# A change to a kernel

A Trainium2 kernel in raw Bass. Each change is traced through the code before it is run; then its result is given, and at the end why.

## The inputs

From the reference program:

~~~python
kernel_name = 'mk_vit_tower_d1_tok_img1024_r4_246456'
~~~

The reference program's inputs, by name, type and shape:

~~~text
x: float32 [64, 96, 96, 3]
L0_tok_W_proj: float32 [256, 768]
L0_tok_b_proj: float32 [256]
L0_tok_pos_emb: float32 [36, 256]
L0_attn_Wq: float32 [256, 1024]
L0_attn_Wk: float32 [256, 1024]
L0_attn_Wv: float32 [256, 1024]
L0_attn_Wb: float32 [256, 8]
L0_attn_Wa: float32 [256, 8]
L0_attn_Wo: float32 [1024, 256]
L0_attn_ln1_w: float32 [256]
L0_attn_ln1_b: float32 [256]
L0_attn_ln2_w: float32 [256]
L0_attn_ln2_b: float32 [256]
L0_attn_W1: float32 [256, 1024]
L0_attn_b1: float32 [1024]
L0_attn_W2: float32 [1024, 256]
L0_attn_b2: float32 [256]
L0_ffn_norm_w: float32 [256]
L0_ffn_router_w: float32 [256, 8]
L0_ffn_w1: float32 [8, 256, 512]
L0_ffn_w3: float32 [8, 256, 512]
L0_ffn_w2: float32 [8, 512, 256]
~~~

## The kernel

This version passes the check below. Parts that the changes do not touch are left out, as marked.

~~~python
from contextlib import ExitStack
import concourse.bass as bass
from concourse import mybir
ALU = mybir.AluOpType
ACT = mybir.ActivationFunctionType
F32 = mybir.dt.float32
F16 = mybir.dt.float16
U32 = mybir.dt.uint32
U16 = mybir.dt.uint16
AX_X = mybir.AxisListType.X
IMAGES = 64
SEQ = 36
D = 256
# ... lines 14 to 16 left out
E, FE = 8, 512
# ... lines 18 to 23 left out
KD = D // 128
RU = 6
RT = RU * TPU
# ... lines 27 to 34 left out
WS = 64.0
OS = 16.0
WCOLS = KD * H * DK
WALL = 6 * WCOLS
RP = 512
QK_PIECES, REST_PIECES = 2 * WCOLS // RP, 4 * WCOLS // RP
QS = 256.0
PIECES = 24
EARLY_PIECES = 18
EB = 5
PIECE = 3 * E * KD * FE // PIECES
ONE = 1
DMA_SEMAPHORES = ("gathered", "scattered", "back", "stored", "out_stored", "small_stored", "w_stored", "w_loaded", "x_loaded", "e_loaded", "e_stored", "tables", "w_raw", "n_stored", "h_stored", "n_loaded", "h_loaded", "loaded", "r_loaded")
SEMAPHORES = {
    "grams": """qk_ready qk_act qk_hi qk_lo sq_ready sq_used gram_ready gram_taken logits_ready gates_taken norms_taken
        sums inv masks cleared order built solved mixed w_free stored0 stored1 small_stored loaded w_stored
        r_hi r_lo r_loaded0 r_loaded1""".split(),
    "tokens": """x_loaded0 x_loaded1 x_hi x_lo tok_ready tok_taken var_ready root_ready n_ready nt_ready nt_scaled nt_hi nt_lo
        order w_hi w_lo w_loaded0 w_loaded1""".split(),
    "mix": """w_loaded v_ready v_act v_hi v_lo o_ready o_hi o_lo wo_ready x2_taken h_ready n_ready nt_ready nt_scaled nt_hi nt_lo
        a_ready a_act a_hi a_lo y_ready y_taken order var_ready root_ready made
        e_hi e_lo e_loaded0 e_loaded1 e_loaded2 e_loaded3 e_loaded4 e_stored0 e_stored1 e_stored2 e_stored3 e_stored4 rows_ready n_stored0 n_stored1 h_stored""".split(),
    "weights": "p_loaded p_hi p_lo s_loaded s_hi pos_loaded consts made x0_lo".split(),
}
# ... lines 59 to 65 stand in the diff
    def turn(self, base):
        self.base, self.n = base, 0
    def link(self, ins):
        self.n += 1
        ins.then_inc(self.sem, 1)
        self.engine.wait_ge(self.sem, self.base + self.n)
    def behind(self, ins):
        self.n += 1
        ins.then_inc(self.sem, 1)
        self.engine.wait_ge(self.sem, self.base + self.n - 1)
def settle(engine, sem):
    engine.wait_ge(sem, 0)
def passes(hi_a, lo_a, hi_b, lo_b):
    return [(hi_a, hi_b), (lo_a, hi_b), (hi_a, lo_b)]
def route_constants(nc, pool, m, made):
    nc.gpsimd.memset(m.earlier[:], 1.0).then_inc(made, 1)
    nc.gpsimd.memset(m.all_ones[:], 1.0).then_inc(made, 1)
    nc.gpsimd.memset(m.not_first[:], 1.0).then_inc(made, 1)
    nc.gpsimd.memset(m.ones_row[:], 1.0).then_inc(made, 1)
    exact = dict(allow_small_or_imprecise_dtypes=True)
    nc.gpsimd.iota(m.expert_no[:], [[1, E]], base=0, channel_multiplier=0, **exact).then_inc(made, 1)
    nc.gpsimd.iota(m.by128[:], [[128, IMAGES * SEQ // 128]], base=0, channel_multiplier=0, **exact).then_inc(made, 1)
    nc.gpsimd.iota(m.tile_no[:], [[1, SLOT_TILES]], base=0, channel_multiplier=0, **exact).then_inc(made, 1)
# ... lines 89 to 96 left out
def phase_tokens(nc, m):
    with ExitStack() as own:
        def sb(name, shape, dt):
            return own.enter_context(nc.sbuf_tensor("t_" + name, shape, dt))
        (x_loaded0, x_loaded1, x_hi, x_lo, tok_ready, tok_taken, var_ready, root_ready, n_ready, nt_ready, nt_scaled, nt_hi, nt_lo,
         order, w_hi, w_lo, *w_loaded) = m.sems["tokens"]
        p_loaded, p_hi, p_lo, s_loaded, s_hi, pos_loaded, consts, made, x0_lo = m.sems["weights"]
# ... lines 104 to 118 left out
        def _(sp):
# ... lines 120 to 127 left out
            def bring_w(u):
                if u >= 2:
                    sp.wait_ge(w_lo, u - 1)
                sp.dma_start(piece[u % 2][:], m.wqk_in[u]).then_inc(w_loaded[u % 2], 16)
# ... lines 132 to 134 left out
            for dst, src in m.plain[:2]:
                sp.dma_start(dst, src).then_inc(pos_loaded, 16)
            for src, _, _, stage in small:
                sp.dma_start(stage[:], src).then_inc(s_loaded, 16)
            for dst, src in m.plain[2:]:
                sp.dma_start(dst, src).then_inc(consts, 16)
# ... lines 141 to 143 left out
            for phase in ("grams", "mix", "moe"):
                for name, s in zip(SEMAPHORES[phase], m.sems[phase]):
# ... lines 146 to 152 left out
        def _(act):
            def split_x(u):
# ... lines 155 to 157 left out
                nc.scalar.activation(xh[u % 2][:], xin[u % 2][:], ACT.Copy).then_inc(x_hi, 1)
            def weights(u):
                act.wait_ge(w_loaded[u % 2], 16 * (u // 2 + 1))
                nc.scalar.activation(m.wall_hi[:, u * RP:(u + 1) * RP], piece[u % 2][:], ACT.Copy, scale=WS).then_inc(w_hi, 1)
            def split_nt(u):
                if u == 0:
                    act.wait_ge(consts, 16 * (len(m.plain) - 1))
                    nc.scalar.activation(m.norm_ws[:], m.norm_w[:], ACT.Copy, scale=WS)
                    for k in range(KD):
                        nc.scalar.activation(m.router_w[:, k * E:(k + 1) * E], router[:, k * E:(k + 1) * E], ACT.Copy,
                                             scale=m.norm_w[:, k:k + 1])
# ... lines 169 to 171 left out
                for k in range(KD):
                    last = nc.scalar.activation(nts[u % 2][:, k, :], nt_ps[u % 2][:, k, :], ACT.Identity,
                                                scale=m.ln1[:, 0, k:k + 1], bias=m.ln1[:, 1, k:k + 1])
                last.then_inc(nt_scaled, 1)
                act.wait_ge(nt_scaled, u + 1)
                nc.scalar.activation(m.nt_hi[:, u, :, :], nts[u % 2][:], ACT.Copy).then_inc(nt_hi, 1)
            act.wait_ge(p_loaded, 16)
            nc.scalar.activation(m.wp_hi[:], p_stage[:], ACT.Copy, scale=WS).then_inc(p_hi, 1)
# ... lines 180 to 182 left out
            for _, hi, _, stage in small:
                nc.scalar.activation(hi[:], stage[:], ACT.Copy, scale=WS).then_inc(s_hi, 1)
            weights(0)
            for u in range(UNITS):
# ... lines 187 to 190 left out
                if u + 1 < UNITS:
                    weights(u + 1)
# ... lines 193 to 267 left out
        def _(dve):
            chain = Chain(dve, order)
            chain.turn(0)
            def norms(u):
# ... lines 272 to 274 left out
                nc.vector.scalar_tensor_tensor(m.h[:, u, :], tok_ps[p], 1.0 / WS, m.pos[:], ALU.mult, ALU.add).then_inc(tok_taken, 1)
# ... lines 276 to 293 left out
                if u + 1 < UNITS:
                    weights(u + 1)
# ... lines 296 to 305 left out
            def weights(u):
                dve.wait_ge(w_hi, u + 1)
                nc.vector.scalar_tensor_tensor(m.wall_lo[:, u * RP:(u + 1) * RP], piece[u % 2][:], WS, m.wall_hi[:, u * RP:(u + 1) * RP],
                                               ALU.mult, ALU.subtract).then_inc(w_lo, 1)
            dve.wait_ge(p_hi, 1)
            nc.vector.scalar_tensor_tensor(m.wp_lo[:], p_stage[:], WS, m.wp_hi[:], ALU.mult, ALU.subtract).then_inc(p_lo, 1)
# ... lines 312 to 318 left out
            for _, hi, lo, stage in small:
                nc.vector.scalar_tensor_tensor(lo[:], stage[:], WS, hi[:], ALU.mult, ALU.subtract)
            weights(0)
# ... lines 322 to 325 left out
def phase_attend(nc, m):
    (qk_ready, qk_act, qk_hi, qk_lo, sq_ready, sq_used, gram_ready, gram_taken, logits_ready, gates_taken,
     norms_taken, sums, inv, masks, cleared, order, built, solved, mixed, w_free, stored0, stored1, small_stored, loaded, w_stored, r_hi, r_lo, *r_loaded) = m.sems["grams"]
    (w_loaded, v_ready, v_act, v_hi, v_lo, o_ready, o_hi, o_lo, wo_ready, x2_taken, h_ready, n_ready, nt_ready, nt_scaled, nt_hi, nt_lo,
     a_ready, a_act, a_hi, a_lo, y_ready, y_taken, mix_order, var_ready, root_ready, made, e_hi, e_lo, *e_sems) = m.sems["mix"]
# ... lines 331 to 333 left out
    m.n_loaded, m.n_stored, m.h_stored = m.sems["moe"][-2], n_stored1, h_stored
    m.roots_per_turn = 2
    stored = [stored0, stored1]
    with ExitStack() as own:
        def sb(name, shape, dt):
            return own.enter_context(nc.sbuf_tensor("g_" + name, shape, dt))
# ... lines 340 to 380 left out
        e_raw = [whole(gram)[:, 0:PIECE], whole(gram)[:, PIECE:2 * PIECE]] + [whole(q)[:, 0:PIECE] for q in square]
        early_hi, early_lo = (t[:, 0:4].rearrange("p u k t -> p (u k t)") for t in (m.nt_hi, m.nt_lo))
        v_cols = len(GROUPS) * 1024
        e_half = ([whole(w_out)[:, c * PIECE:(c + 1) * PIECE] for c in range(2)] + [w[:, v_cols:v_cols + PIECE] for w in m.wqk]
                  + [t[:, c * PIECE:(c + 1) * PIECE] for t in (early_hi, early_lo) for c in range(2)]
                  + [m.wp_lo[:, 0:PIECE], whole(gram).bitcast(F16)[:, 4 * PIECE:5 * PIECE]])
        e_high, e_low = e_half[0::2], e_half[1::2]
        EARLY_WIDE = 4
        EARLY_UNITS = EARLY_WIDE * RU_ROWS // UT + 1
        E_UNITS = {5: (0, 5, 6), 6: (6, 11, 13), 7: (13, EARLY_PIECES, EARLY_PIECES)}
# ... lines 391 to 398 left out
        def _(pe):
# ... lines 400 to 438 left out
            def values(u, t0, t1):
                for t in range(t0, t1):
# ... lines 441 to 454 left out
            def mix(u):
                pe.wait_ge(w_loaded, 128 * u + 128)
# ... lines 457 to 570 left out
        def _(act):
            def take(u, h):
# ... lines 573 to 575 left out
                nc.scalar.activation(gsb[h // 4][:, h % 4, :, :].rearrange("p c n -> p (c n)"),
                                     m.ps[:, 4 + h % 2, 0:PAIRS * 72], ACT.Copy).then_inc(gram_taken, 1)
            def head(u, h):
# ... lines 579 to 582 left out
                nc.scalar.activation(qks[p][:], m.ps[:, 2 * p:2 * p + 2, 0:UT], ACT.Silu, scale=1.0 / WS).then_inc(qk_act, 1)
# ... lines 584 to 586 left out
                nc.scalar.activation(m.qk_hi[p][:, 0:2 * UT].rearrange("p (c t) -> p c t", c=2), qks[p][:], ACT.Copy).then_inc(qk_hi, 1)
# ... lines 588 to 594 left out
            def rest(i):
                act.wait_ge(r_loaded[i % 2], 16 * (i // 2 + 1))
                at_col = REST0 + i * RP
                nc.scalar.activation(m.wall_hi[:, at_col:at_col + RP], r_stage[i % 2], ACT.Copy, scale=WS).then_inc(r_hi, 1)
                if 1 <= i < REST_PIECES - 1:
                    bring(i + 1)
            def gates(u):
# ... lines 602 to 604 left out
                nc.scalar.activation(ba_sb[:], m.ps[0:2 * H, 6, 0:UT], ACT.Sigmoid, scale=1.0 / WS).then_inc(gates_taken, 1)
            def values(u, t0, t1):
                for t in range(t0, t1):
# ... lines 608 to 612 left out
                    nc.scalar.activation(vs[half][0:rows, :], m.ps[0:rows, t % BANKS, :], ACT.Silu, scale=1.0 / WS).then_inc(v_act, 1)
# ... lines 614 to 616 left out
                    nc.scalar.activation(v_h[g][0:rows, half * 512:half * 512 + 512], vs[half][0:rows, :], ACT.Copy).then_inc(v_hi, 1)
            def heads(u):
                act.wait_ge(wo_ready, ONE + u)
                for h in range(H):
                    act.wait_ge(o_ready, ONE + u * H + h + 1)
                    nc.scalar.activation(ot_h[:, h, :], m.ps[:, h % BANKS, 0:UT], ACT.Copy, scale=OS / QS).then_inc(o_hi, 1)
            def rows_over(u):
                act.wait_ge(nt_ready, ONE + u + 1)
                act.wait_ge(nt_lo, ONE + u)
                for k in range(KD):
                    last = nc.scalar.activation(nts[:, k, :], nt_ps[:, k, :], ACT.Identity, scale=m.ln2[:, 0, k:k + 1], bias=m.ln2[:, 1, k:k + 1])
# ... lines 628 to 630 left out
                nc.scalar.activation(ht_h[:], nts, ACT.Copy).then_inc(nt_hi, 1)
            def feed(u):
                act.wait_ge(y_ready, ONE + u)
                for f in range(FC):
# ... lines 635 to 638 left out
                    nc.scalar.activation(a_s[f % 2][:], m.ps[:, inner_bank(f), 0:UT], ACT.Gelu, scale=1.0 / WS,
                                         bias=m.b1[:, f:f + 1]).then_inc(a_act, 1)
                    act.wait_ge(a_act, ONE + n + 1)
                    nc.scalar.activation(at_h[:, f, :], a_s[f % 2][:], ACT.Copy).then_inc(a_hi, 1)
# ... lines 643 to 646 left out
            for u in range(UNITS):
# ... lines 648 to 660 left out
                nc.scalar.activation(qn_sb[:], sum_ps, ACT.Copy).then_inc(norms_taken, 1)
# ... lines 662 to 666 left out
            def expert_hi(t):
# ... lines 668 to 670 left out
                if t < 2 * E:
                    for k in range(KD):
                        half = slice(None), slice(k * FE, k * FE + FE)
                        last = nc.scalar.activation(e_high[t % EB][half], e_raw[t % EB][half], ACT.Copy, scale=m.norm_ws[:, k:k + 1])
                else:
                    last = nc.scalar.activation(e_high[t % EB], e_raw[t % EB], ACT.Copy, scale=WS)
# ... lines 677 to 759 left out
        def _(dve):
# ... lines 761 to 770 left out
            def rest(i):
                dve.wait_ge(r_hi, ONE + i + 1)
                at_col = REST0 + i * RP
                nc.vector.scalar_tensor_tensor(m.wall_lo[:, at_col:at_col + RP], r_stage[i % 2], WS, m.wall_hi[:, at_col:at_col + RP],
# ... lines 775 to 878 left out
            def residual(u):
# ... lines 880 to 882 left out
                nc.vector.scalar_tensor_tensor(x2[:], out_ps, 1.0 / (WS * OS), m.n1[:, u, :], ALU.mult, ALU.add).then_inc(x2_taken, 1)
# ... lines 884 to 899 left out
            def rows_done(u):
                dve.wait_ge(h_ready, ONE + 2 * u + 2)
                dve.wait_ge(y_ready, ONE + u + 1)
                nc.vector.scalar_tensor_tensor(m.h[:, u, :], fed_ps, 1.0 / WS, m.h[:, u, :], ALU.mult, ALU.add).then_inc(y_taken, 1)
# ... lines 904 to 925 left out
            def expert_lo(t):
# ... lines 927 to 932 left out
                else:
                    last = nc.vector.scalar_tensor_tensor(e_low[t % EB], e_raw[t % EB], WS, e_high[t % EB], ALU.mult, ALU.subtract)
# ... lines 935 to 976 left out
        def _(sp):
            def store_unit(u):
                sp.wait_ge(gates_taken, ONE + u + 1)
                for c, dst in enumerate([m.beta_d, m.alpha_d]):
                    sp.dma_start(dst[u].rearrange("i h t -> h i t"),
                                 ba_sb[c * H:(c + 1) * H, :].rearrange("h (i t) -> h i t", t=SEQ)).then_inc(small_stored, 16)
                for b in range(2):
                    sp.wait_ge(gram_taken, ONE + u * H + 4 * b + 4)
                    for par in range(2):
                        dst = m.gram_d[u].rearrange("(c par) h s n -> par h s c n", par=2)
                        for hh in range(4):
                            sp.dma_start(dst[par, 4 * b + hh], gsb[b][64 * par:64 * par + SEQ, hh, :, :]).then_inc(stored[b], 16)
# ... lines 989 to 1003 left out
            def load_unit(u):
                sp.wait_ge(o_ready, ONE + H * u)
                for g, (i0, n) in enumerate(GROUPS):
                    for j in range(n):
                        sp.dma_start(m.wbd[g][SEQ * j:SEQ * (j + 1), :, j, :],
                                     m.w_d[u, i0 + j].rearrange("h s n -> s h n")).then_inc(w_loaded, 16)
# ... lines 1010 to 1035 left out
            def expert_in(t):
                if t >= EB:
                    sp.wait_ge(e_lo, ONE + t - EB + 1)
                sp.dma_start(e_raw[t % EB], m.experts[t]).then_inc(e_loaded[t % EB], 16)
            def expert_out(t):
                sp.wait_ge(e_lo, ONE + t + 1)
                sp.dma_start(m.ehi_d[:, t, :], e_high[t % EB]).then_inc(e_stored[t % EB], 16)
                sp.dma_start(m.elo_d[:, t, :], e_low[t % EB]).then_inc(e_stored[t % EB], 16)
# ... lines 1044 to 1046 left out
            for u, (t0, _, t1) in E_UNITS.items():
                for t in range(t0, t1):
                    expert_out(t)
                    if t + EB < EARLY_PIECES:
                        expert_in(t + EB)
                if u + 2 < UNITS:
                    load_unit(u + 2)
                store_rows(u - 2)
            store_rows(UNITS - 2)
            sp.wait_ge(n_stored0, 16 * EARLY_UNITS)
            for w in range(EARLY_WIDE):
                sp.dma_start(spread(m.wide_n[:, w, :]), m.wide_rows(m.n_d)[w]).then_inc(m.n_loaded, 16)
            store_rows(UNITS - 1)
            for p in range(EB):
                sp.wait_ge(e_stored[p], 32 * len(range(p, EARLY_PIECES, EB)))
SLOT_US = 1.9
SOLVE_UNITS = 3
FIRST_CODE = 1024
RMS_EPS = 1e-6
GATE_EPS = 1e-9
SLOT_TILES = (2 * IMAGES * SEQ + E * 127) // 128
ROWS = SLOT_TILES * 128
def phase_moe(nc, m):
    sems = m.sems["moe"]
    with ExitStack() as own:
        def sb(name, shape, dt):
            return own.enter_context(nc.sbuf_tensor("e_" + name, shape, dt))
# ... lines 1074 to 1081 stand in the diff
        wide = [sb(f"wide{i}", [128, TPU * 2 * D], F32) for i in range(2)]
        stage = [w[:, 0:TPU * D].rearrange("p (j d) -> p j d", d=D) for w in wide]
        scratch = [sb(f"scratch{i}", [128, D], F32) for i in range(3)]
        zt = [sb(f"zt{i}", [128, KD, RU_ROWS], F32) for i in range(2)]
        logit, ex = sb("logit", [128, RT, E], F32), sb("ex", [128, RT, E], F32)
        top, index = sb("top", [128, RT, 8], F32), sb("index", [128, RT, 8], U32)
        total, inv, den = sb("total", [128, RT], F32), sb("inv", [128, RT], F32), sb("den", [128, RT], F32)
        score = sb("score", [128, 2, RT], F32)
        pick = sb("pick", [128, RT, 2], F32)
        mask = [sb(f"mask{c}", [128, E, RT], F32) for c in range(2)]
        both = sb("both", [128, E, RT], F32)
        counts, running = sb("counts", [128, E, RT], F32), sb("running", [128, E, RT], F32)
        place, chosen = sb("place", [128, E, RT], F32), sb("chosen", [128, E, RT], F32)
        slot_f, slot_i = sb("slot_f", [128, 2, RT], F32), sb("slot_i", [128, 2, RT], U32)
# ... lines 1096 to 1102 stand in the diff
        table = sb("table", [1, SLOT_TILES], mybir.dt.int32)
        TC = 6
        at_row = [sb(f"at_row{i}", [128, 128, TC], F16) for i in range(2)]
        at_tile = [sb(f"at_tile{i}", [128, SLOT_TILES, TC], F16) for i in range(2)]
        row_tab, tile_tab = sb("row_tab", [128, 128, TC], F16), sb("tile_tab", [128, SLOT_TILES, TC], F16)
        code = sb("code", [128, SLOT_TILES], F16)
        who, empty, goes = sb("who", [128, SLOT_TILES], F32), sb("empty", [128, SLOT_TILES], F32), sb("goes", [128, SLOT_TILES], F32)
        token, target = sb("token", [128, SLOT_TILES], U32), sb("target", [128, SLOT_TILES], U32)
        gate = [sb(f"gate{c}", [128, RT], F32) for c in range(2)]
        raw = sb("raw", [128, 3, PIECE], F32)
        cut = lambda i, n: raw[:].rearrange("p s n -> p (s n)")[:, i:i + n]
        xs = [cut(p * D, D) for p in range(4)]
        xt_h, xt_l = [sb(f"xt_h{p}", [128, D], F16) for p in range(2)], [sb(f"xt_l{p}", [128, D], F16) for p in range(2)]
        si = [cut(4 * D + p * FE, FE) for p in range(2)]
        g = [cut(4 * D + 2 * FE + p * FE, FE) for p in range(2)]
        assert 4 * D + 4 * FE <= 3 * PIECE
        BACKS = 4
        EARLY_WIDE = 4
        assert LATE_PIECES == RU and EARLY_PIECES >= 2 * E
        yb = [w.rearrange("p (j c d) -> p j c d", c=2, d=D) for w in
              [wide[0][:], wide[1][:]] + [cut(i * TPU * 2 * D, TPU * 2 * D)[0:128] for i in range(2)]]
        gt_h, gt_l = sb("gt_h", [128, FE], F16), sb("gt_l", [128, FE], F16)
        ys = [sb(f"ys{p}", [128, D], F32) for p in range(2)]
        Q = SLOT_TILES
        assert Q % 2 == 1
        XT, GT, Y = 4, 5, 6
        log_ps = [m.ps[0:128, 4 + b, 0:TPU * E] for b in range(4)]
        pre_ps, cnt_ps = m.ps[0:128, 5, 0:E * RT], m.ps[0:128, 6, 0:E * RT]
        who_ps = m.ps[:, 7, 0:Q]
        flat = lambda a: a.rearrange("p a b -> p (a b)")
        STEPS = [(c, t) for c in range(2) for t in range(0, RT, TC)]
        total_out = lambda r: m.wide_h if r == LOOPS - 1 else m.wide_n
        zn_rows = m.zn_d.rearrange("(u j p) d -> u p j d", j=TPU, p=128)
        y_rows = m.y_d[0:2 * IMAGES * SEQ, :].rearrange("(u j p c) d -> u p j c d", j=TPU, p=128, c=2)
        per_round = {}
        for sem, count in [(sq_act, RU), (sum_ready, 1), (root_ready, 1), (zn_ready, RU), (zt_ready, RU), (zt_taken, RU),
                           (logit_ready, RU), (logit_out, RU), (shifted, 1), (exp_ready, 1), (picked, 1), (counted, 1),
                           (spread_ready, len(STEPS)), (spread_used, len(STEPS)), (places_ready, 1), (targets_ready, 1), (xt_ready, Q), (xt_hi, Q), (xt_lo, Q),
                           (up1_ready, Q), (up3_ready, Q), (silu_ready, Q), (g_ready, Q), (gt_ready, Q), (gt_hi, Q), (gt_lo, Q),
                           (y_ready, Q), (y_taken, Q), (used, RU), (base_ready, 0)]:
            per_round[sem.name] = (ONE, count)
        for group, count in [(gathered, Q), (scattered, Q), (back, RU), (zn_stored, RU)]:
            for i, sem in enumerate(group):
                per_round[sem.name] = (0, 16 * len(range(i, count, len(group))))
        def since(r):
            return lambda sem: per_round[sem.name][0] + r * per_round[sem.name][1]
        block = own.enter_context(nc.Block())
# ... lines 1150 to 1167 stand in the diff
                        sp.dma_start(spread(m.wide_h[:, w, :]), m.wide_rows(m.h_d)[w]).then_inc(h_loaded, 16)
                for p in range(2):
                    sp.wait_ge(scattered[p], 16 * ((Q + 1 - p) // 2) + stood(scattered[p]))
                for u in range(RU):
                    if u >= BACKS:
                        sp.wait_ge(used, u - BACKS + 1 + stood(used))
                    sp.dma_start(yb[u % BACKS], y_rows[u]).then_inc(back[u % BACKS], 16)
        @block.gpsimd
        def _(pool):
            exact = dict(allow_small_or_imprecise_dtypes=True)
            nc.gpsimd.iota(row_tab[:], [[1, 128], [0, TC]], base=0, channel_multiplier=0, **exact).then_inc(tables, 1)
            nc.gpsimd.iota(tile_tab[:], [[1, Q], [0, TC]], base=0, channel_multiplier=0, **exact).then_inc(tables, 1)
            for r in range(LOOPS):
                stood = since(r)
                pool.wait_ge(sum_ready, 1 + stood(sum_ready))
                nc.gpsimd.tensor_tensor(rms[:], ssv[:], m.minus_half[:, 0:RT], ALU.pow).then_inc(root_ready, 1)
                for b in range(2):
                    pool.wait_ge(zn_stored[b], 16 * RU // 2 + stood(zn_stored[b]))
                pool.wait_ge(places_ready, 1 + stood(places_ready))
                def gather(q):
                    if q >= 4:
                        pool.wait_ge(xt_ready, q - 3 + stood(xt_ready))
                    nc.gpsimd.indirect_dma_start(xs[q % 4][:], None, m.zn_d,
# ... lines 1191 to 1194 left out
                for q in range(Q):
                    if q + 4 < Q:
                        gather(q + 4)
                    pool.wait_ge(y_taken, q + 1 + stood(y_taken))
                    nc.gpsimd.indirect_dma_start(m.y_d, bass.IndirectOffsetOnAxis(ap=target[:, q:q + 1], axis=0),
                                                 ys[q % 2][:], None).then_inc(scattered[q % 2], 16)
                    if r == LOOPS - 1 and q < RU:
                        if q == 0:
                            pool.wait_ge(h_loaded, 16 * RU)
                        nc.gpsimd.tensor_tensor(m.wide_h[:, q, :], m.wide_h[:, q, :], m.wide_n[:, q, :], ALU.add).then_inc(base_ready, 1)
                for p in range(2):
                    pool.wait_ge(scattered[p], 16 * ((Q + 1 - p) // 2) + stood(scattered[p]))
        def expert_loop(engine, body):
            body(0, 0, None, True, True)
            body(1, 1, None, True, True)
            with engine.Fori(1, (Q - 3) // 2) as i:
                body(i * 2, 0, i, True, True)
                body(i * 2 + 1, 1, i, True, True)
            body(Q - 3, 0, (Q - 3) // 2, True, True)
            body(Q - 2, 1, (Q - 3) // 2, False, True)
            body(Q - 1, 0, (Q - 1) // 2, False, False)
        @block.tensor
        def _(pe):
            def turn_over(r, u, b):
# ... lines 1219 to 1225 stand in the diff
                    for j in range(TPU):
                        last = nc.tensor.transpose(m.ps[:, 2 * b + k, j * 128:(j + 1) * 128], m.wide_n[:, u, j * D + k * 128:j * D + (k + 1) * 128],
                                                   m.ident[0:128, 0:128])
                last.then_inc(zt_ready, 1)
            def logits(r, u, b):
                pe.wait_ge(zt_taken, u + (1 + since(r)(zt_taken)))
                if u >= 4:
                    pe.wait_ge(logit_out, u - 3 + since(r)(logit_out))
                for j in range(TPU):
                    for k in range(KD):
                        last = nc.tensor.matmul(log_ps[u % 4][:, j * E:(j + 1) * E], zt[b][:, k, j * 128:(j + 1) * 128],
                                                m.router_w[:, k * E:(k + 1) * E], start=(k == 0), stop=(k == KD - 1))
                last.then_inc(logit_ready, 1)
            def slots(r):
                stood = since(r)
                pe.wait_ge(picked, 1 + stood(picked))
                nc.tensor.matmul(pre_ps, m.earlier[:], flat(both[:]), start=True, stop=True)
                nc.tensor.matmul(cnt_ps, m.all_ones[:], flat(both[:]), start=True, stop=True).then_inc(counted, 1)
                for n, (c, t0) in enumerate(STEPS):
                    pe.wait_ge(spread_ready, n + 1 + stood(spread_ready))
                    for t in range(TC):
                        last = nc.tensor.matmul(who_ps, at_row[n % 2][:, :, t], at_tile[n % 2][:, :, t],
                                                start=(n == 0 and t == 0), stop=(n == len(STEPS) - 1 and t == TC - 1))
                    last.then_inc(spread_used, 1)
            def loop(r):
                stood = since(r)
# ... lines 1252 to 1265 left out
                    for k in range(KD):
                        for x, w in passes(xt_h[p][:, k * 128:(k + 1) * 128], xt_l[p][:, k * 128:(k + 1) * 128], whi, wlo):
                            last = nc.tensor.matmul(m.ps[:, 2 * p + c, :], x, w[:, bass.ds(e * (KD * FE) + k * FE, FE)],
                                                    start=(n == 0), stop=(n == 3 * KD - 1))
                            n += 1
                    last.then_inc((up1_ready, up3_ready)[c], 1)
                def inner_over(q, p):
                    pe.wait_ge(g_ready, q + (1 + stood(g_ready)))
                    pe.wait_ge(gt_hi, q + stood(gt_hi))
                    pe.wait_ge(gt_lo, q + stood(gt_lo))
                    for f in range(FE // 128):
                        last = nc.tensor.transpose(m.ps[:, GT, f * 128:(f + 1) * 128], g[p][:, f * 128:(f + 1) * 128], m.ident[:])
                    last.then_inc(gt_ready, 1)
                def down(q, e):
                    pe.wait_ge(gt_hi, q + (1 + stood(gt_hi)))
                    pe.wait_ge(gt_lo, q + (1 + stood(gt_lo)))
                    pe.wait_ge(y_taken, q + stood(y_taken))
                    n = 0
                    for f in range(FE // 128):
                        for x, w in passes(gt_h[:, f * 128:(f + 1) * 128], gt_l[:, f * 128:(f + 1) * 128], m.e2_hi, m.e2_lo):
                            last = nc.tensor.matmul(m.ps[:, Y, 0:D], x, w[:, bass.ds(e * (FE // 128 * D) + f * D, D)],
                                                    start=(n == 0), stop=(n == 3 * FE // 128 - 1))
                            n += 1
# ... lines 1289 to 1295 stand in the diff
                e0 = expert(0)
                up(0, 0, 0, e0)
                up(0, 0, 1, e0)
                def turn(q, p, e, rows_buf, nth, more_rows, more_up):
                    e_next = expert(q + 1) if more_up else None
                    inner_over(q, p)
                    if more_rows:
                        rows_over(q + 2, rows_buf, nth)
                    if more_up:
                        up(q + 1, 1 - p, 0, e_next)
                        up(q + 1, 1 - p, 1, e_next)
                    down(q, e)
                    return e_next
                assert (Q - 3) % 4 == 0
                with nc.tensor.Fori(0, (Q - 3) // 4) as i:
                    e = expert(i * 4)
                    for r in range(4):
                        e = turn(i * 4 + r, r % 2, e, (r + 2) % 4, i + (r + 2) // 4, True, True)
                e = turn(Q - 3, 0, expert(Q - 3), 2, (Q - 3) // 4, True, True)
                e = turn(Q - 2, 1, e, 0, 0, False, True)
                turn(Q - 1, 0, e, 0, 0, False, False)
            for r in range(LOOPS):
                turn_over(r, 0, 0)
                for u in range(1, RU):
                    turn_over(r, u, u % 2)
                    logits(r, u - 1, (u - 1) % 2)
                logits(r, RU - 1, (RU - 1) % 2)
                slots(r)
                loop(r)
        @block.scalar
        def _(act):
            def turned(r, u):
                act.wait_ge(zt_ready, u + 1 + since(r)(zt_ready))
                if u >= 2:
                    act.wait_ge(logit_ready, u - 1 + since(r)(logit_ready))
                nc.scalar.activation(zt[u % 2][:], m.ps[:, 2 * (u % 2):2 * (u % 2) + 2, 0:RU_ROWS], ACT.Copy).then_inc(zt_taken, 1)
            def logits(r, u):
                act.wait_ge(logit_ready, u + 1 + since(r)(logit_ready))
# ... lines 1334 to 1340 stand in the diff
                    last = nc.scalar.activation(scratch[j][:], m.wide_n[:, u, j * D:(j + 1) * D], ACT.Square, accum_out=ss[:, u * TPU + j:u * TPU + j + 1])
                last.then_inc(sq_act, 1)
            def normed(r, u):
                b = u % 2
                if u >= 2:
                    act.wait_ge(zn_stored[b], 16 * (u // 2) + since(r)(zn_stored[b]))
# ... lines 1347 to 1352 stand in the diff
                    act.wait_ge(xt_ready, q + (1 + stood(xt_ready)))
                    nc.scalar.activation(xt_h[p][:], m.ps[:, XT, 0:D], ACT.Copy).then_inc(xt_hi, 1)
                def gated(q, p):
                    act.wait_ge(up1_ready, q + (1 + stood(up1_ready)))
                    nc.scalar.activation(si[p][:], m.ps[:, 2 * p, :], ACT.Silu, scale=1.0 / WS).then_inc(silu_ready, 1)
                def body(q, p, i, more_rows, more_up):
                    act.wait_ge(gt_ready, q + (1 + stood(gt_ready)))
                    act.wait_ge(y_ready, q + stood(y_ready))
                    nc.scalar.activation(gt_h[:], m.ps[:, GT, :], ACT.Copy).then_inc(gt_hi, 1)
                    if more_rows:
                        act.wait_ge(up3_ready, q + (1 + stood(up3_ready)))
                        rows_in(q + 2, p)
                    if more_up:
                        gated(q + 1, 1 - p)
                rows_in(0, 0)
# ... lines 1368 to 1395 stand in the diff
            for u in range(RU):
                act.wait_ge(used, u + 1 + since(LOOPS - 1)(used))
                act.dma_start(m.out[u], m.wide_h[:, u, :]).then_inc(out_stored, 16)
            act.wait_ge(out_stored, 16 * RU)
        @block.vector
        def _(dve):
            chain = Chain(dve, order)
            chain.turn(ONE)
            def combine(r, u):
                b, z = u % BACKS, total_out(r)
                dve.wait_ge(back[b], 16 * (u // BACKS + 1) + since(r)(back[b]))
                for c in range(2):
                    for j in range(TPU):
                        row = z[:, u, j * D:(j + 1) * D]
                        ins = nc.vector.scalar_tensor_tensor(row, yb[b][:, j, c, :], gate[c][:, u * TPU + j:u * TPU + j + 1], row, ALU.mult, ALU.add)
                    if c == 0:
                        chain.link(ins)
                    else:
                        ins.then_inc(used, 1)
            def best(r, u):
                dve.wait_ge(logit_out, u + 1 + since(r)(logit_out))
                for t in range(u * TPU, (u + 1) * TPU):
                    ins = nc.vector.max(top[:, t, :], logit[:, t, :])
# ... lines 1419 to 1422 left out
            def later_squares(r):
                dve.wait_ge(sq_act, RU + since(r)(sq_act))
                nc.vector.tensor_scalar(ssv[:], ss[:], 1.0 / D, RMS_EPS, ALU.mult, ALU.add).then_inc(sum_ready, 1)
            def route(r):
                stood = since(r)
# ... lines 1428 to 1454 left out
                for n, (c, t0) in enumerate(STEPS):
                    if n >= 2:
                        dve.wait_ge(spread_used, n - 1 + stood(spread_used))
                    eight = lambda t: t[:, c, t0:t0 + TC].unsqueeze(1)
                    if r == 0 and n == 0:
                        dve.wait_ge(tables, 2)
# ... lines 1461 to 1483 left out
            def gates(r):
                stood = since(r)
# ... lines 1486 to 1496 left out
            def loop(r):
                stood = since(r)
                def rows_in(q, p):
                    dve.wait_ge(xt_hi, q + (1 + stood(xt_hi)))
                    nc.vector.tensor_tensor(xt_l[p][:], m.ps[:, XT, 0:D], xt_h[p][:], ALU.subtract).then_inc(xt_lo, 1)
                def gated(q, p):
                    dve.wait_ge(silu_ready, q + (1 + stood(silu_ready)))
                    dve.wait_ge(up3_ready, q + (1 + stood(up3_ready)))
                    nc.vector.scalar_tensor_tensor(g[p][:], m.ps[:, 2 * p + 1, :], 1.0 / WS, si[p][:], ALU.mult, ALU.mult).then_inc(g_ready, 1)
                def body(q, p, i, more_rows, more_up):
                    dve.wait_ge(gt_hi, q + (1 + stood(gt_hi)))
                    nc.vector.tensor_tensor(gt_l[:], m.ps[:, GT, :], gt_h[:], ALU.subtract).then_inc(gt_lo, 1)
                    if more_rows:
                        rows_in(q + 2, p)
                    if more_up:
                        gated(q + 1, 1 - p)
                    if i is not None:
                        dve.wait_ge(scattered[p], i * 16 + stood(scattered[p]))
                    dve.wait_ge(y_ready, q + (1 + stood(y_ready)))
                    nc.vector.tensor_scalar(ys[p][:], m.ps[:, Y, 0:D], 1.0 / WS, None, ALU.mult).then_inc(y_taken, 1)
                rows_in(0, 0)
                rows_in(1, 1)
                gates(r)
                gated(0, 0)
                expert_loop(nc.vector, body)
            for r in range(LOOPS):
# ... lines 1523 to 1529 stand in the diff
                        ins = best(r, u)
                else:
                    for u in range(RU):
                        combine(r - 1, u)
                        if u >= 2:
                            best(r, u - 2)
                    later_squares(r)
                    for u in range(RU - 2, RU):
                        ins = best(r, u)
                chain.link(ins)
                route(r)
                loop(r)
            dve.wait_ge(base_ready, RU + ONE)
            for u in range(RU):
                combine(LOOPS - 1, u)
            dve.wait_ge(used, RU + since(LOOPS - 1)(used))
class Memory:
    pass
def build(nc, a, out):
    ctx = ExitStack()
    with ctx:
        m = Memory()
        m.out = out
        def sb(name, shape, dt):
            return ctx.enter_context(nc.sbuf_tensor(name, shape, dt))
        m.x = a["x"]
        m.sems = {k: [ctx.enter_context(nc.semaphore(f"{k}_{n}")) for n in names] for k, names in SEMAPHORES.items()}
# ... lines 1557 to 1560 left out
        m.wide_h, m.wide_n = h_all[:, 0:RU, :], n1_all[:, 0:RU, :]
# ... lines 1562 to 1581 left out
        m.experts = a["experts"]
        m.ehi_d, m.elo_d = (dram(n, (128, PIECES, PIECE), F16) for n in ("ehi_d", "elo_d"))
        with ExitStack() as att:
            def sa(name, shape, dt):
                return att.enter_context(nc.sbuf_tensor(name, shape, dt))
# ... lines 1587 to 1609 left out
        with ExitStack() as moe:
            def sm(name, shape, dt):
                return moe.enter_context(nc.sbuf_tensor(name, shape, dt))
            m.zn_d, m.y_d = dram("zn_d", (IMAGES * SEQ, D), F32), dram("y_d", (2 * IMAGES * SEQ + ROWS, D), F32)
            m.experts_hi, m.experts_lo = (sm("experts_" + n, [128, PIECES, PIECE], F16) for n in ("hi", "lo"))
            halves = [w.rearrange("p t n -> p (t n)") for w in (m.experts_hi, m.experts_lo)]
# ... lines 1616 to 1618 left out
def kernel(x, L0_tok_W_proj, L0_tok_b_proj, L0_tok_pos_emb, L0_attn_Wq, L0_attn_Wk, L0_attn_Wv, L0_attn_Wb, L0_attn_Wa,
# ... lines 1620 to 1630 left out
    def experts(w):
# ... lines 1632 to 1638 left out
    arrays = {
# ... lines 1640 to 1648 left out
        "experts": np.ascontiguousarray(np.concatenate([experts(w) for w in (L0_ffn_w1, L0_ffn_w3, L0_ffn_w2)], axis=1).reshape(
            128, PIECES, PIECE).transpose(1, 0, 2)),
# ... lines 1651 to 1655 left out
    out = nc.dram_tensor("out_dram", (RU, 128, TPU * D), F32, kind="ExternalOutput").ap()
# ... lines 1657 to 1659 left out
    return y.reshape(RU, 128, TPU, D).transpose(0, 2, 1, 3).reshape(IMAGES, SEQ, D)
~~~

## The check

Each version is built for the chip and then run in the instruction-level simulator with its race detector on. The run must end, and the outputs must be finite and agree with the reference within bounds. A version can fail by a data race, a semaphore race, a deadlock, NaN or inf, wrong values, a read of memory that it has not written, or a refusal by the build. The simulator fills memory that was never written with NaN and refuses most reads of bytes that still belong to an earlier tile. The race detector takes semaphore waits and drains, with what follows from them, as order. Queue order serves between TensorE's matmuls and transposes, except in the row-tile case below; on another engine it does not order a compute instruction's write after an earlier compute instruction's read, whatever the distance. It also counts as data races, when nothing orders them, two engines on one PSUM bank and 32-partition quadrant, reads included; two matmuls from different row tiles of one tiling mode into one bank and quadrant; and two Pool instructions in which different Q7 cores both read or both write the same 16 partitions, the cores being counted from each operand's start partition. A wait on an engine's compute instruction covers its earlier compute instructions. Most reads of SBUF or PSUM bytes last written under another tensor's name are refused, padding included.

## Change 1, to the kernel above

~~~diff
--- before.py
+++ after.py
@@ -59,7 +59,7 @@
 SEMAPHORES["moe"] = """sq_act sum_ready root_ready zn_ready zt_ready zt_taken logit_ready logit_out shifted exp_ready
         order picked counted spread_ready spread_used places_ready targets_ready gathered0 gathered1 gathered2 gathered3 xt_ready xt_hi
         xt_lo up1_ready up3_ready silu_ready g_ready gt_ready gt_hi gt_lo y_ready y_taken scattered0 scattered1 back0 back1 back2 back3
-        used stored0 stored1 base_ready out_stored w_loaded tables w_hi w_lo w_raw0 w_raw1 w_raw2 n_loaded h_loaded""".split()
+        used stored0 stored1 base_ready out_stored w_loaded tables w_hi w_lo w_raw0 w_raw1 w_raw2 w_raw3 w_raw4 w_raw5 n_loaded h_loaded""".split()
 class Chain:
     def __init__(self, engine, sem):
         self.engine, self.sem, self.base, self.n = engine, sem, 0, 0
@@ -1074,8 +1074,7 @@
         (sq_act, sum_ready, root_ready, zn_ready, zt_ready, zt_taken, logit_ready, logit_out, shifted, exp_ready, order, picked, counted,
          spread_ready, spread_used, places_ready, targets_ready, gathered0, gathered1, gathered2, gathered3, xt_ready, xt_hi, xt_lo,
          up1_ready, up3_ready, silu_ready, g_ready, gt_ready, gt_hi, gt_lo, y_ready, y_taken, scattered0, scattered1,
-         back0, back1, back2, back3, used, stored0, stored1, base_ready, out_stored, w_loaded, tables, w_hi, w_lo, w_raw0, w_raw1, w_raw2, n_loaded, h_loaded) = sems
-        w_raw = [w_raw0, w_raw1, w_raw2]
+         back0, back1, back2, back3, used, stored0, stored1, base_ready, out_stored, w_loaded, tables, w_hi, w_lo, *w_raw, n_loaded, h_loaded) = sems
         gathered, scattered, zn_stored = [gathered0, gathered1, gathered2, gathered3], [scattered0, scattered1], [stored0, stored1]
         back = [back0, back1, back2, back3]
         ss, ssv, rms = sb("ss", [128, RT], F32), sb("ssv", [128, RT], F32), sb("rms", [128, RT], F32)
@@ -1096,7 +1095,8 @@
         part_i, row_f, tile_f = sb("part_i", [128, 2, RT], U32), sb("row_f", [128, 2, RT], F16), sb("tile_f", [128, 2, RT], F16)
         TPE = IMAGES * SEQ // 128
         LATE_PIECES = PIECES - EARLY_PIECES
-        PARTS = [(0, EARLY_PIECES // 2), (EARLY_PIECES // 2, EARLY_PIECES)]
+        lows = m.experts_lo[:].rearrange("p t n -> p (t n)").bitcast(F32)
+        raw_piece = lambda i: lows[:, i * PIECE:(i + 1) * PIECE]
         more = sb("more", [128, E, TPE], F32)
         tiles, upto, before = sb("tiles", [128, E], F32), sb("upto", [128, E], F32), sb("before", [128, E], F32)
         past, tab = sb("past", [1, SLOT_TILES, E], F32), sb("tab", [1, SLOT_TILES], F32)
@@ -1150,18 +1150,22 @@
         @block.sync
         def _(sp):
             spread = lambda t: t.rearrange("p (j d) -> p j d", d=D)
+            def bring_raw(i):
+                sp.dma_start(raw_piece(i), m.experts[EARLY_PIECES + i]).then_inc(w_raw[i], 16)
+            for i in range(3):
+                bring_raw(i)
             sp.wait_ge(m.n_stored, 16 * 2)
             for w in range(EARLY_WIDE, RU):
                 sp.dma_start(spread(m.wide_n[:, w, :]), m.wide_rows(m.n_d)[w]).then_inc(n_loaded, 16)
-            for i in range(LATE_PIECES):
-                if i >= 3:
-                    sp.wait_ge(w_lo, ONE + i - 2)
-                sp.dma_start(raw[:, i % 3, :], m.experts[EARLY_PIECES + i]).then_inc(w_raw[i % 3], 16)
+            for i in range(3, LATE_PIECES):
+                bring_raw(i)
+            for src, dst, (t0, t1) in ((m.ehi_d, m.experts_hi, (0, EARLY_PIECES // 2)), (m.ehi_d, m.experts_hi, (EARLY_PIECES // 2, EARLY_PIECES)),
+                                       (m.elo_d, m.experts_lo, (2 * LATE_PIECES, EARLY_PIECES)), (m.elo_d, m.experts_lo, (0, 2 * LATE_PIECES))):
+                if t0 == 0 and dst is m.experts_lo:
+                    sp.wait_ge(w_lo, ONE + LATE_PIECES)
+                sp.dma_start(dst[:, t0:t1, :], src[:, t0:t1, :]).then_inc(w_loaded, 16)
             for r in range(LOOPS):
                 stood = since(r)
-                for u in range(RU):
-                    sp.wait_ge(zn_ready, u + 1 + stood(zn_ready))
-                    sp.dma_start(zn_rows[u], stage[u % 2]).then_inc(zn_stored[u % 2], 16)
                 if r == 0:
                     sp.wait_ge(m.h_stored, 16 * UNITS)
                     for w in range(RU):
@@ -1219,7 +1223,7 @@
                 if r >= 1:
                     pe.wait_ge(used, u + 1 + since(r - 1)(used))
                 else:
-                    pe.wait_ge(n_loaded, 16 * (u + 1) if u >= EARLY_WIDE else 16 * EARLY_WIDE)
+                    pe.wait_ge(n_loaded, 16 * RU if u >= EARLY_WIDE else 16 * EARLY_WIDE)
                 if u >= 2:
                     pe.wait_ge(zt_taken, u - 1 + since(r)(zt_taken))
                 for k in range(KD):
@@ -1289,7 +1293,7 @@
                     last.then_inc(y_ready, 1)
                 pe.wait_ge(places_ready, 1 + stood(places_ready))
                 if r == 0:
-                    pe.wait_ge(w_loaded, 16 * 2 * len(PARTS))
+                    pe.wait_ge(w_loaded, 16 * 4)
                     pe.wait_ge(w_lo, ONE + LATE_PIECES)
                 for q in range(2):
                     rows_over(q, q, 0)
@@ -1334,7 +1338,7 @@
                 nc.scalar.activation(flat(logit[:, u * TPU:(u + 1) * TPU, :]), log_ps[u % 4], ACT.Copy).then_inc(logit_out, 1)
             def squares(r, u):
                 if r == 0:
-                    act.wait_ge(n_loaded, 16 * (u + 1) if u >= EARLY_WIDE else 16 * EARLY_WIDE)
+                    act.wait_ge(n_loaded, 16 * RU if u >= EARLY_WIDE else 16 * EARLY_WIDE)
                 if r + u >= 1:
                     act.wait_ge(sq_act, u + since(r)(sq_act))
                 for j in range(TPU):
@@ -1347,6 +1351,9 @@
                 for j in range(TPU):
                     last = nc.scalar.activation(stage[b][:, j, :], m.wide_n[:, u, j * D:(j + 1) * D], ACT.Copy, scale=rms[:, u * TPU + j:u * TPU + j + 1])
                 last.then_inc(zn_ready, 1)
+            def rows_out(r, u):
+                act.wait_ge(zn_ready, u + 1 + since(r)(zn_ready))
+                act.dma_start(zn_rows[u], stage[u % 2]).then_inc(zn_stored[u % 2], 16)
             def loop(r):
                 stood = since(r)
                 def rows_in(q, p):
@@ -1368,28 +1375,24 @@
                 rows_in(1, 1)
                 gated(0, 0)
                 expert_loop(nc.scalar, body)
-            def weights(c):
-                t0, t1 = PARTS[c]
-                act.dma_start(m.experts_hi[:, t0:t1, :], m.ehi_d[:, t0:t1, :]).then_inc(w_loaded, 16)
-                act.dma_start(m.experts_lo[:, t0:t1, :], m.elo_d[:, t0:t1, :]).then_inc(w_loaded, 16)
             def late_piece(i):
-                act.wait_ge(w_raw[i % 3], 16 * (i // 3 + 1))
-                nc.scalar.activation(m.experts_hi[:, EARLY_PIECES + i, :], raw[:, i % 3, :], ACT.Copy, scale=WS).then_inc(w_hi, 1)
-            weights(0)
+                act.wait_ge(w_raw[i], 16)
+                nc.scalar.activation(m.experts_hi[:, EARLY_PIECES + i, :], raw_piece(i), ACT.Copy, scale=WS).then_inc(w_hi, 1)
             for r in range(LOOPS):
                 for u in range(RU):
                     turned(r, u)
                     if u >= 1:
                         logits(r, u - 1)
                     if r == 0:
-                        if u == 0:
-                            weights(1)
                         late_piece(u)
                     squares(r, u)
                 logits(r, RU - 1)
                 act.wait_ge(root_ready, 1 + since(r)(root_ready))
                 for u in range(RU):
                     normed(r, u)
+                    if u >= 1:
+                        rows_out(r, u - 1)
+                rows_out(r, RU - 1)
                 act.wait_ge(shifted, 1 + since(r)(shifted))
                 nc.scalar.activation(ex[:], ex[:], ACT.Exp).then_inc(exp_ready, 1)
                 loop(r)
@@ -1523,7 +1526,7 @@
                 if r == 0:
                     for u in range(RU):
                         dve.wait_ge(w_hi, ONE + u + 1)
-                        nc.vector.scalar_tensor_tensor(m.experts_lo[:, EARLY_PIECES + u, :], raw[:, u % 3, :], WS, m.experts_hi[:, EARLY_PIECES + u, :],
+                        nc.vector.scalar_tensor_tensor(m.experts_lo[:, EARLY_PIECES + u, :], raw_piece(u), WS, m.experts_hi[:, EARLY_PIECES + u, :],
                                                        ALU.mult, ALU.subtract).then_inc(w_lo, 1)
                         if u == RU - 1:
                             later_squares(r)
~~~

### Trace

1. Hunks in order.
   - The moe semaphore list gains `w_raw3..5`. The unpack uses `*w_raw`.
   - `PARTS` is replaced by `lows`/`raw_piece`, an F32 view of `m.experts_lo`.
   - `sp` brings six raw pieces into that view, then issues four weight loads on `w_loaded`. It loses the `zn_ready` waits and the zn stores.
   - PE and ACT waits on `n_loaded` for u>=4 become `16 * RU`.
   - The PE wait on `w_loaded` is written `16 * 4`.
   - ACT gains `rows_out` (zn stores), loses `weights`, and `late_piece` reads `raw_piece(i)`.
   - DVE reads `raw_piece(u)`.

2. Names and semaphore count. `*w_raw` sits between `w_lo` and `n_loaded, h_loaded`, so it takes six names. `m.sems["moe"][-2]` is still `n_loaded`. The totals are 29 grams, 18 tokens, 42 mix, 9 weights and 56 moe, which makes 154, below the 256 the Trainium skill's overview gives. The lines that start non-DMA semaphores at ONE are left out. `w_raw` is in `DMA_SEMAPHORES` and the numbered forms already existed, so the new ones follow the same name pattern.

3. Which bytes does the view cover? PIECE = 3*8*2*512/24 = 1024. `experts_lo` holds 24*1024 F16 per partition, or 12288 F32. `raw_piece(0)` is F32 0..1023, which is bytes 0..4095 and F16 pieces 0 and 1. `raw_piece(3)` covers pieces 6 and 7, and `raw_piece(5)` covers pieces 10 and 11. The DVE outputs are pieces 18..23, clear of all of these. The third weight load writes 12..17 (2*LATE_PIECES = 12), also clear. The fourth writes 0..11, exactly the raw bytes. Starts are multiples of 4096 bytes, so F32 alignment holds relative to the tensor, and the flattened row is contiguous. Both views carry the name of the same tensor.

4. Can the fourth load overwrite a raw piece still being read? It stands behind `sp.wait_ge(w_lo, ONE + LATE_PIECES)`, that is 7. DVE increments `w_lo` six times from 1, so 7 needs all six subtracts. Each subtract waited `w_hi >= ONE + u + 1`, and each ACT copy waited `w_raw[i] >= 16`. The raw DMAs, the ACT reads and the DVE reads are therefore all complete. The last subtract's wait closes it.

5. Can the first raw DMAs hit bytes still used by the attend phase? At once they write pieces 0..5 of `experts_lo`. The removed `weights(0)` wrote pieces 0..8 of both halves at the start of ACT's block, with no wait in front. The new immediate footprint is a subset, and the rest now comes after the `m.n_stored` wait. The `elo_d`/`ehi_d` loads need the attend stores landed: `sp` itself waited `e_stored[p]` for `32 * len(range(p, EARLY_PIECES, EB))` at the end of attend, and now issues the loads itself. No new exposure.

6. Do all four loads land before use? The order is hi 0..8, hi 9..17, lo 12..17, lo 0..11. Together with the computed 18..23 all 24 pieces are covered in both halves. `w_loaded` reaches 64 only with all four complete, and PE waits for 64 plus `w_lo` 7. ACT writes hi 18..23, disjoint from the hi loads.

7. Can `sp` stall on `w_lo` in a cycle? The six raw DMAs and the two wide_n loads are issued before that wait.
   - ACT u=0: `turned` needs `zt_ready`, from PE on n_loaded 64. Then `late_piece(0)` and `squares`.
   - ACT u=3: `late_piece(3)` needs `w_raw[3]`, already issued.
   - ACT u=5: needs n_loaded 96, also issued.
   - Apart from `n_loaded`, PE needs only `zt_taken` and `logit_out` there, both from ACT.
   - DVE consumes `w_hi` 2..7 before its first `best`, and ACT does not need `best` there.
   `w_lo` reaches 7 and `sp` goes on.

8. The `n_loaded` wait for u=4 was 80 and is now 96. Four increments of 16 come from attend and two from moe, so 96 is the full total and is reachable. The DMA page warns of two DMAs sharing a semaphore; a full total leaves no ambiguity. The 64 wait for u<4 and the DMAs that feed it have the same relation as in the version stated to pass: the two later loads still follow the `n_stored` wait.

9. Stage buffers, by hand. ACT order: normed 0, normed 1, rows_out 0, normed 2, rows_out 1, normed 3, rows_out 2, normed 4, rows_out 3, normed 5, rows_out 4, rows_out 5. normed 2 waits stored[0] >= 16, and rows_out 0 is already issued. normed 3 waits stored[1] >= 16, after rows_out 1. normed 5 waits stored[1] >= 32, after rows_out 3. No self-deadlock. Each store waits `zn_ready >= u + 1` plus base, so ACT's write has completed before the DMA reads. Each semaphore ends at 48 per round, matching `per_round`.

10. What did the removed `zn_ready` waits on `sp` also order? The `yb[0]`/`yb[1]` loads overwrite the same `wide` buffers. `sp` waits for all `scattered`. The pool issues scatters only after waiting `zn_stored[b] >= 48` for both, so the stores have finished reading. The wide_h loads now start earlier, behind `h_stored`. In the moe lines `wide_h` is touched next by Pool after `h_loaded`, and by DVE after `base_ready`. The n stores are covered by `m.n_stored` and the attend wait on `n_stored0`. Closed.

11. Later rounds: can ACT overwrite `zn_d` or `stage` early? normed(r+1, 0) follows `root_ready`, from `sum_ready`, which DVE gives after all six combines. Those waited `back`, which `sp` issued after every scatter. The scatters follow `y_taken` for every q, hence every gather that fed it. Both the gathers' reads and the combines' reads are over.

12. `raw` no longer receives pieces, so who writes it first? `xs` is written by the gathers, `si` by ACT, `g` by DVE, and `yb[2..3]` by the back DMAs, each before its reader. Would a gather skip empty slots and leave NaN? The index lines are left out. `y_d` has ROWS spare rows for empty slots, which suggests full rows, but nothing printed settles the token values. The verdict does not rest on it.

13. Operands: ACT and DVE read F32 from SBUF and write F16 to SBUF, and the DMAs are F32 to F32 and F16 to F16 without casts. ACT may issue plain DMAs (HWDGE). All are legal.

14. Weighing: no fault follows from the printed lines. The riskiest new access is the `elo_d` load over the raw pieces, closed by `sp.wait_ge(w_lo, ONE + LATE_PIECES)`. The remaining doubts are the widening bitcast and unprinted gather behaviour. The forecast is a pass.

Verdict before the run: it passes the check (chance of passing: 86 in 100).

### Result

The version passed the check.

## Why change 1 passed

A near version failed with a semaphore race:

~~~text
SemaphoreRace: PE (I-11875) waits for semaphore $252 moe_n_loaded >= 80, which can be met by SP (I-11077) (incremented it to 80) and also by SP (I-11078) (incremented it to 96): on hardware the wait may pass after either.
~~~

From that version to this one:

~~~diff
--- before.py
+++ after.py
@@ -1224,5 +1224,5 @@
                     pe.wait_ge(used, u + 1 + since(r - 1)(used))
                 else:
-                    pe.wait_ge(n_loaded, 16 * (u + 1) if u >= EARLY_WIDE else 16 * EARLY_WIDE)
+                    pe.wait_ge(n_loaded, 16 * RU if u >= EARLY_WIDE else 16 * EARLY_WIDE)
                 if u >= 2:
                     pe.wait_ge(zt_taken, u - 1 + since(r)(zt_taken))
@@ -1339,5 +1339,5 @@
             def squares(r, u):
                 if r == 0:
-                    act.wait_ge(n_loaded, 16 * (u + 1) if u >= EARLY_WIDE else 16 * EARLY_WIDE)
+                    act.wait_ge(n_loaded, 16 * RU if u >= EARLY_WIDE else 16 * EARLY_WIDE)
                 if r + u >= 1:
                     act.wait_ge(sq_act, u + since(r)(sq_act))
~~~

The easiest place to break is the pair of loads of `m.wide_n[:, w, :]` for w = 4 and 5. `sp` issues them back to back, and both add 16 to `n_loaded`. With `EARLY_WIDE` at 4 the total goes from 64 to 96. PE and ACT now wait `16 * RU` = 96 for both u = 4 and u = 5, which only the two loads together can reach.

The near version asked for `16 * (u + 1)` = 80 at u = 4. Its message names PE waiting for 80, which SP's I-11077 or I-11078 could meet. The differing lines remove that intermediate value on PE and ACT alike; the message names only PE.

The message gives the rule: a wait must not be satisfiable by different unordered increments. The Trainium skill's DMA page gives the hardware ground: engines finish independently, so two DMAs in flight on one semaphore can fill a partial count before the first has landed. A chip could therefore read stale rows in the near version (not run).

The earlier passing kernel also waited for 80 over back-to-back loads. The altered DMA stream likely exposed the pair, but no run isolates that.

The overwritten raw pieces are kept safe by `sp.wait_ge(w_lo, ONE + LATE_PIECES)` before the last `elo_d` load.

The trace in hindsight. The forecast was right. Step 8 decided it: 64 from attend plus 32 from moe makes 96, the full total, and it cites the hazard of two DMAs sharing a semaphore. Step 4 correctly closes the raw-piece overwrite with `w_lo` at 7.

Step 7 is false in "DVE consumes `w_hi` 2..7 before its first `best`". `ins = best(r, u)` stands inside the same loop, so `best` 0 to 4 precede the last subtract. `w_lo` still reaches 7, because the `logit_out` increments that `best` 0 to 4 wait for do not depend on DVE there.

The doubt in step 12, resting on left-out gather lines, and the bitcast doubt in step 14 are settled for the simulator by the pass. Step 2 also rested on left-out initialisation lines.

To carry over. When a change alters the DMAs around loads that share one semaphore, check every partial-count wait while more than one is in flight; unless waits already passed show that enough of the loads have landed, the full total, an ordering of the uncounted increments after the counted ones, or an ordering of them after the wait, must identify the loads that have landed.
